# A change to a kernel

A Trainium2 kernel in raw Bass. Each change is traced through the code before it is run; then its result is given, and at the end why.

## The inputs

From the reference program:

~~~python
kernel_name = 'mk_hybrid_d2_jaxref_r8_81f2cd'
~~~

The reference program's inputs, by name, type and shape:

~~~text
L0_attn_a_x: float32 [32, 256, 128]
L0_attn_a_W_dq: float32 [32, 128]
L0_attn_a_W_uq: float32 [128, 32]
L0_attn_a_W_dkv: float32 [32, 128]
L0_attn_a_W_uk: float32 [128, 32]
L0_attn_a_W_uv: float32 [128, 32]
L0_attn_a_W_o: float32 [128, 128]
L0_attn_b_Wq: float32 [128, 128]
L0_attn_b_Wk: float32 [128, 128]
L0_attn_b_Wv: float32 [128, 128]
L0_attn_b_Wo: float32 [128, 128]
L0_ffn_gate_w: float32 [8, 128]
L0_ffn_w1: float32 [8, 128, 128]
L0_ffn_b1: float32 [8, 128]
L0_ffn_w2: float32 [8, 128, 128]
L0_ffn_b2: float32 [8, 128]
L0_ffn_w3: float32 [8, 128, 128]
L0_ffn_b3: float32 [8, 128]
L0_ffn_sw1: float32 [256, 128]
L0_ffn_sw2: float32 [256, 128]
L0_ffn_sw3: float32 [128, 256]
L1_attn_a_Wq: float32 [128, 1024]
L1_attn_a_Wk: float32 [128, 1024]
L1_attn_a_Wv: float32 [128, 1024]
L1_attn_a_Wo: float32 [1024, 128]
L1_attn_a_proj: float32 [64, 64]
L1_attn_b_Wq: float32 [128, 128]
L1_attn_b_Wk: float32 [128, 128]
L1_attn_b_Wv: float32 [128, 128]
L1_attn_b_Wb: float32 [128, 4]
L1_attn_b_conv_q_w: float32 [128, 4]
L1_attn_b_conv_k_w: float32 [128, 4]
L1_attn_b_conv_v_w: float32 [128, 4]
L1_attn_b_local_w: float32 [128, 7]
L1_attn_b_mid_w: float32 [128, 25]
L1_attn_b_r_w1: float32 [184, 368]
L1_attn_b_r_b1: float32 [368]
L1_attn_b_r_w2: float32 [368, 16]
L1_attn_b_r_b2: float32 [16]
L1_attn_b_mix_w: float32 [4, 32]
L1_attn_b_onorm_w: float32 [32]
L1_attn_b_Wo: float32 [128, 128]
L1_ffn_gate_w: float32 [128, 8]
L1_ffn_w1: float32 [8, 128, 512]
L1_ffn_w2: float32 [8, 512, 128]
~~~

## The kernel

This version passes the check below. Parts that the changes do not touch are left out, as marked.

~~~python
from contextlib import ExitStack
import numpy as np
import concourse.bass as bass
from concourse import mybir
F32 = mybir.dt.float32
BF16 = mybir.dt.bfloat16
ALU = mybir.AluOpType
ACT = mybir.ActivationFunctionType
AX = mybir.AxisListType
# ... lines 10 to 16 stand in the diff
    def __init__(self, sem, per, credit):
        self.sem, self.per, self.credit = sem, per, per if credit else 0
    def now(self, i, n=None):
        return i * self.per + (self.per if n is None else n) + self.credit
    def last(self, i, n=None):
        assert self.credit
        return i * self.per + (self.per if n is None else n)
class Stage:
    def __init__(self, nc, name):
        self.nc, self.name, self.ctx = nc, name, ExitStack()
        self.counters = []
    def __enter__(self):
        self.ctx.__enter__()
        return self
    def sb(self, name, shape, dt=F32):
        return self.ctx.enter_context(self.nc.sbuf_tensor(f"{self.name}_{name}", shape, dt))
    def ps(self, name, cols, dt=F32):
        return self.ctx.enter_context(self.nc.psum_tensor(f"{self.name}_{name}", [P, cols], dt))
    def semaphore(self, name, per, credit=False):
        s = Counter(self.ctx.enter_context(self.nc.semaphore(f"{self.name}_{name}")), per, credit)
        self.counters.append(s)
        return s
    def chain(self):
        return self.semaphore("vector_chain", 1)
    def give_credits(self, eng):
        for s in self.counters:
            if s.credit:
                eng.sem_inc(s.sem, s.credit)
# ... lines 45 to 51 left out
class Chain:
    def __init__(self, eng, counter):
        self.eng, self.sem, self.n = eng, counter.sem, 0
    def restart(self):
        self.eng.sem_clear(self.sem)
        self.n = 0
    def mark(self, ins):
        self.n += 1
        ins.then_inc(self.sem, 1)
        return self.n
    def need(self, n):
        self.eng.wait_ge(self.sem, n)
    def link(self, ins):
        self.need(self.mark(ins))
def const_table():
    p = np.arange(P)[:, None]
    f = np.arange(P)[None, :]
    parts = {
        "ident": (p == f),
        "neg_after": np.where(f > p, NEG, 0.0),
        "upto_f": (p <= f),
        "head_rows": ((p // 8) % 4 == np.arange(4)[None, :]),
# ... lines 74 to 78 left out
        "same_head8": (p // 8 == f // 8),
# ... lines 80 to 93 left out
    def c(self, name):
        a, b = CONST_AT[name]
        return self.consts[:, a:b]
def residual(sh, vec, c, i, y, done):
    x = sh.x[:, bass.ds(2 * i, 2), :]
    n = c.mark(vec.tensor_tensor(x, x, y, ALU.add))
    c.need(n)
    for k in range(2):
        ins = vec.bn_stats(sh.stats[:, bass.ds(2 * i + k, 1), :], sh.x[:, bass.ds(2 * i + k, 1), :])
    if done is not None:
        ins.then_inc(done.sem, 1)
def front_vector(sh, st, vec, ch, i, xhat):
    for k in range(2):
        ins = vec.tensor_scalar(xhat[:, k, :], sh.x[:, bass.ds(2 * i + k, 1), :],
                                sh.mean[:, bass.ds(2 * i + k, 1)], sh.rstd[:, bass.ds(2 * i + k, 1)],
                                ALU.subtract, ALU.mult)
    return ins
def finish_stats(sh, name):
    nc = sh.nc
    with Stage(nc, name) as st:
# ... lines 114 to 116 left out
        with nc.Block() as block:
            s, mean, rstd = sh.stats, sh.mean[:, 0:sh.tiles], sh.rstd[:, 0:sh.tiles]
            @block.vector
            def _(vec):
# ... lines 121 to 126 left out
                vec.scalar_tensor_tensor(var[:], var[:], 1.0 / D, dm[:], ALU.mult, ALU.add).then_inc(var_ready.sem, 1)
# ... lines 128 to 131 left out
            def _(act):
                act.wait_ge(var_ready.sem, 1)
                act.activation(var[:], var[:], ACT.Sqrt).then_inc(std_ready.sem, 1)
def latent_attention(sh, w):
    nc, NH, HS, L = sh.nc, 16, 8, 32
    SCALE = float(HS) ** -0.5
    NS = sh.seqs
    with Stage(nc, "latent") as st:
# ... lines 140 to 142 left out
        xhat, xT = st.sb("xhat", [P, 2, P]), st.sb("xT", [P, T])
        q_h, k_f = st.sb("q_h", [P, 4, T]), st.sb("k_f", [P, T])
        v_pad = st.sb("v_pad", [P, 2, NH * (P + HS)])
# ... lines 146 to 149 left out
        S = st.ps("scores", 2048)
        PT = st.ps("probsT_ps", 1024)
        FR = st.ps("front_ps", 512)
        O = st.ps("out_ps", 512)
        ch = st.chain()
        prep = st.semaphore("prep", 1)
        prep_sb = st.semaphore("prep_sb", 1)
        zeroed = st.semaphore("zeroed", 1)
        xhat_ready = st.semaphore("xhat_ready", 1)
        xT_ps, xT_sb = st.semaphore("xT_ps", 1), st.semaphore("xT_sb", 1)
        qk_ps, v_ps = st.semaphore("qk_ps", 1), st.semaphore("v_ps", 1)
        q_ready, k_ready, v_ready = (st.semaphore(n, 1) for n in ("q_ready", "k_ready", "v_ready"))
        scored = st.semaphore("scored", 6)
# ... lines 163 to 165 left out
        turned = st.semaphore("turned", 6, True)
        turned_sb = st.semaphore("turned_sb", 6, True)
        summed = st.semaphore("summed", 6, True)
        yT_sb, y_turned = st.semaphore("yT_sb", 1), st.semaphore("y_turned", 1)
        out_read = st.semaphore("out_read", 1, True)
        def unit(u):
            g, jp = u // 2, u % 2
# ... lines 173 to 176 left out
        def by_head(u, ap):
            g, jp = u // 2, u % 2
            rows = (0, 4) if g == 0 else (2 * g - 2, 2 * g)
            return ap.rearrange("p (j r) -> p j r", r=4)[:, 2 * jp:2 * jp + 2, rows[0]:rows[1]]
        with nc.Block() as block:
            @block.gpsimd
            def _(pool):
                st.give_credits(pool)
                pool.memset(v_pad[:], 0.0).then_inc(zeroed.sem, 1)
            @block.tensor
            def _(pe):
                def mm(out, lhsT, rhs):
                    return pe.matmul(out, lhsT, rhs, start=True, stop=True)
# ... lines 190 to 198 left out
                def turn_x():
                    for k in range(2):
                        ins = pe.transpose(FR[:, 128 * k:128 * k + 128], xhat[:, k, :], sh.c("ident"))
                    ins.then_inc(xT_ps.sem, 1)
                def project_qk():
                    mm(FR[:, 0:T], wq[:], xT[:])
                    mm(FR[:, T:2 * T], wk[:], xT[:]).then_inc(qk_ps.sem, 1)
                def project_v():
                    for k in range(2):
                        ins = mm(FR[:, 128 * k:128 * k + 128], xT[:, 128 * k:128 * k + 128], wv[:])
                    ins.then_inc(v_ps.sem, 1)
# ... lines 210 to 213 left out
                with pe.Fori(0, NS) as i:
                    def scores(u):
                        tq, heads = unit(u)
# ... lines 217 to 220 left out
                        for j, r, cols in heads:
                            c0, n = cols[0][1], 128 * len(cols)
# ... lines 223 to 235 left out
                    def values(u):
                        pe.wait_ge(turned_sb.sem, turned_sb.now(i, u + 1))
                        tq, heads = unit(u)
# ... lines 239 to 272 left out
            def _(act):
# ... lines 274 to 284 left out
                def take_x():
                    act.copy(xT[:], FR[:, 0:T]).then_inc(xT_sb.sem, 1)
# ... lines 287 to 329 left out
                        ins = vec.tensor_scalar(q_h[:, r, :], FR[:, 0:T], sh.c("head_rows")[:, r:r + 1], None, ALU.mult)
# ... lines 331 to 374 left out
def gate(sh, name, gate_w, logits, xT_all):
    nc, turns, K = sh.nc, sh.seqs // 4, 4
    with Stage(nc, name) as st:
        xhat, xT = st.sb("xhat", [P, 2, K, P]), st.sb("xT", [P, 2, K * P])
        XT = [st.ps(f"xT_ps{j}", 512) for j in range(2)]
        LG = [st.ps(f"logits_ps{j}", 512) for j in range(2)]
        xhat_ready = st.semaphore("xhat_ready", 2)
        turned, xT_sb = st.semaphore("turned", 2, True), st.semaphore("xT_sb", 2, True)
        scored, scored_sb = st.semaphore("scored", 2, True), st.semaphore("scored_sb", 2, True)
# ... lines 384 to 386 left out
            def _(pool):
                st.give_credits(pool)
                with pool.Fori(0, turns) as i:
                    for j in range(2):
                        pool.wait_ge(xT_sb.sem, xT_sb.now(i, j + 1))
                        if xT_all is not None:
                            pool.tensor_copy(xT_all[:, bass.ds(i * 1024 + 512 * j, 512)], xT[:, j, :]).then_inc(kept.sem, 1)
                        else:
                            pool.sem_inc(kept.sem, 1)
            @block.vector
            def _(vec):
                with vec.Fori(0, turns) as i:
                    for j in range(2):
                        vec.wait_ge(turned.sem, turned.last(i, j + 1))
                        for k in range(K):
                            t = 2 * K * i + K * j + k
                            ins = vec.tensor_scalar(xhat[:, j, k, :], sh.x[:, bass.ds(t, 1), :], sh.mean[:, bass.ds(t, 1)],
                                                    sh.rstd[:, bass.ds(t, 1)], ALU.subtract, ALU.mult)
                        ins.then_inc(xhat_ready.sem, 1)
# ... lines 406 to 431 left out
def softmax8(sh, name, logits, after=None):
    nc, n = sh.nc, sh.tiles
    with Stage(nc, name) as st:
        ch, shifted, expd = st.chain(), st.semaphore("shifted", 1), st.semaphore("expd", 1)
# ... lines 436 to 451 left out
            def _(act):
                act.wait_ge(shifted.sem, 1)
                act.activation(logits[:], logits[:], ACT.Exp).then_inc(expd.sem, 1)
def top2_ffn(sh, w, name):
    nc, NE, NS = sh.nc, 8, sh.seqs
    with ExitStack() as ctx:
# ... lines 458 to 483 left out
        with Stage(nc, name) as st:
# ... lines 485 to 489 left out
            GB, MB, Y = (st.ps(n, 512) for n in ("g_ps", "picked_ps", "y_ps"))
# ... lines 491 to 493 left out
            ready = st.semaphore("ready", 1)
# ... lines 495 to 503 left out
            out_ps, out_read = st.semaphore("out_ps", 1, True), st.semaphore("out_read", 1, True)
            with nc.Block() as block:
                @block.gpsimd
                def _(pool):
                    pool.memset(touch[:], 0.0)
                    pool.tensor_copy(identb[:], sh.c("ident")).then_inc(ready.sem, 1)
                    st.give_credits(pool)
                    with pool.Fori(0, NS // 2) as i:
                        pool.wait_ge(spread.sem, spread.last(i))
                        pool.tensor_copy(g[:], g_all[:, bass.ds(4 * i, 4), :])
                        pool.tensor_copy(picked[:], picked_all[:, bass.ds(4 * i, 4), :]).then_inc(staged.sem, 1)
                @block.tensor
                def _(pe):
                    pe.wait_ge(ready.sem, 1)
                    with pe.Fori(0, NS // 2) as i:
                        xT = xT_all[:, bass.ds(i * N2, N2)]
                        def prev(sig, m, n):
                            if m > 0:
                                pe.wait_ge(sig.sem, sig.now(i, m))
                            else:
                                pe.wait_ge(sig.sem, sig.last(i, m + n))
# ... lines 525 to 567 left out
                        pe.wait_ge(out_read.sem, out_read.last(i))
                        pe.wait_ge(x_taken.sem, x_taken.now(i, SH))
                        for k in range(4):
                            t = slice(128 * k, 128 * k + 128)
                            for s in range(2):
                                pe.matmul(Y[:, t], hz[:, s, t], w["B_sw3T"][:, 128 * s:128 * s + 128], start=(k == 0 and s == 0), stop=False,
                                          skip_group_check=True)
                        pe.wait_ge(total.sem, total.now(i))
                        for k in range(4):
                            t = slice(128 * k, 128 * k + 128)
                            ins = pe.matmul(Y[:, t], ysum[:, t], sh.c("ident"), start=False, stop=True, skip_group_check=True)
                        ins.then_inc(out_ps.sem, 1)
                @block.scalar
                def _(act):
                    act.wait_ge(ready.sem, 1)
                    with act.Fori(0, NS // 2) as i:
                        def masks(e):
                            act.wait_ge(spread.sem, spread.now(i, e + 1))
                            if e < 2:
                                act.wait_ge(x_taken.sem, x_taken.last(i))
# ... lines 588 to 591 left out
                        for n in range(STEPS):
                            e = n - SH
                            act.wait_ge(h_ps.sem, h_ps.now(i, n + 1))
                            if n < 2:
                                act.wait_ge(down.sem, down.last(i, NE - 1 + n))
# ... lines 597 to 605 left out
                def _(vec):
                    c = Chain(vec, ch)
                    with vec.Fori(0, NS // 2) as i:
                        c.restart()
                        vec.wait_ge(out_read.sem, out_read.last(i))
                        xT = xT_all[:, bass.ds(i * N2, N2)]
                        def scale(e):
                            vec.wait_ge(spread.sem, spread.now(i, e + 1))
                            vec.tensor_tensor(xs[:, (e + SH) % 4, :], xT, GB[:], ALU.mult).then_inc(scaled.sem, 1)
                        def third(e):
# ... lines 616 to 618 left out
                            vec.scalar_tensor_tensor(t1[:, e % 2, :], X[n % 2][:], w["B_b3T"][:, e:e + 1], picked_f[:, e % 2, :],
                                                     ALU.add, ALU.mult).then_inc(x_taken.sem, 1)
                        def second(e):
# ... lines 622 to 625 left out
                            vec.scalar_tensor_tensor(dst, H[n % 2][:], w["B_b2T"][:, e:e + 1], t1[:, e % 2, :],
                                                     ALU.add, ALU.mult).then_inc(d_taken.sem, 1)
                        scale(0)
                        vec.wait_ge(out_ps.sem, out_ps.last(i))
# ... lines 630 to 633 left out
                            scale(s + 1)
                        third(0)
                        for e in range(NE):
                            second(e)
                            if e + 3 < NE:
                                scale(e + 3)
                            if e + 1 < NE:
                                third(e + 1)
                            if e:
                                vec.wait_ge(d_taken.sem, d_taken.now(i, e + 1))
                                if e > 1:
                                    c.need(m)
                                ins = vec.tensor_tensor(ysum[:], ysum[:], y[:, e % 2, :], ALU.add)
                                if e < NE - 1:
                                    m = c.mark(ins)
                                else:
                                    ins.then_inc(total.sem, 1)
                        vec.wait_ge(out_ps.sem, out_ps.now(i))
                        for s in range(2):
                            residual(sh, vec, c, 2 * i + s, Y[:, T * s:T * s + T].rearrange("p (a b) -> p a b", a=2), out_read if s else None)
def top2_ffn_first(sh, w):
    top2_ffn(sh, w, "ffn_b")
def top2_ffn_second(sh, w):
    top2_ffn(sh, w, "ffn_d")
# ... lines 658 to 832 stand in the diff
    EPS = 1e-6
    V1 = HS + 1
    with Stage(nc, "large") as st:
        wqp, wkp = st.sb("wqp", [P, NH * HS]), st.sb("wkp", [P, NH * HS])
        xhat, xT = st.sb("xhat", [P, 2, P]), st.sb("xT", [P, T])
        e, neg, f = st.sb("e", [P, 2, 2 * T]), st.sb("neg", [P, 2, 2 * T]), st.sb("f", [P, 2, 2 * T])
        v1 = st.sb("v1", [P, 2, NH, V1])
        A, mask3 = st.sb("A", [P, 2, 2, 3 * P]), st.sb("mask3", [P, 3, P])
        den, y, yT = st.sb("den", [P, 2, 4]), st.sb("y", [P, 2, 2, 2, HS]), st.sb("yT", [P, 2, T])
        S = st.ps("scores", 2048)
        QK, O, YT, Y = (st.ps(n, 512) for n in ("qk_ps", "o_ps", "yT_ps", "y_ps"))
        ch = st.chain()
        ready = st.semaphore("ready", 1)
        prep, prep_sb = st.semaphore("prep", 1), st.semaphore("prep_sb", 1)
        xhat_ready = st.semaphore("xhat_ready", 1)
        xT_ps, xT_sb = st.semaphore("xT_ps", 1), st.semaphore("xT_sb", 1)
        v_ps, v_sb = st.semaphore("v_ps", 4), st.semaphore("v_sb", 4, True)
        qk_ps = st.semaphore("qk_ps", NU)
        neg_ready = st.semaphore("neg_ready", NU)
        elu_in, f_ready = st.semaphore("elu_in", NU), st.semaphore("f_ready", NU, True)
        scored, masked, summed = st.semaphore("scored", NU, True), st.semaphore("masked", NU, True), st.semaphore("summed", NU, True)
        y_ready, turned, turned_sb = st.semaphore("y_ready", NU, True), st.semaphore("turned", NU, True), st.semaphore("turned_sb", NU, True)
        projected = st.semaphore("projected", NU, True)
        out_read = st.semaphore("out_read", 1, True)
        with nc.Block() as block:
            def prev(eng, sig, i, m):
                if m > 0:
                    eng.wait_ge(sig.sem, sig.now(i, m))
                else:
                    eng.wait_ge(sig.sem, sig.last(i, m + sig.per))
            @block.gpsimd
            def _(pool):
                st.give_credits(pool)
                pool.memset(v1[:, :, :, HS:V1], 1.0)
                pool.memset(mask3[:, 1, :], 1.0)
                pool.tensor_copy(mask3[:, 0, :], sh.c("upto_f"))
                pool.tensor_copy(mask3[:, 2, :], sh.c("upto_f")).then_inc(ready.sem, 1)
            @block.tensor
            def _(pe):
                def mm(out, lhsT, rhs, start=True, stop=True, **k):
                    return pe.matmul(out, lhsT, rhs, start=start, stop=stop, **k)
                for n, wt in enumerate((w["E_wqT"], w["E_wkT"])):
                    for h in range(NH):
                        ins = mm(S[:, 1024 * n + HS * h:1024 * n + HS * h + HS], wt[:, P * h:P * h + P], w["E_proj"])
                ins.then_inc(prep.sem, 1)
                pe.wait_ge(prep_sb.sem, 1)
                pe.wait_ge(ready.sem, 1)
                def turn_x():
                    for k in range(2):
                        ins = pe.transpose(QK[:, 128 * k:128 * k + 128], xhat[:, k, :], sh.c("ident"))
                    ins.then_inc(xT_ps.sem, 1)
                def project(i, p):
                    prev(pe, f_ready, i, p)
                    c = slice(P * (p % NU), P * (p % NU) + P)
                    mm(QK[:, 0:T], wqp[:, c], xT[:])
                    mm(QK[:, T:2 * T], wkp[:, c], xT[:]).then_inc(qk_ps.sem, 1)
                pe.wait_ge(xhat_ready.sem, 1)
                turn_x()
                pe.wait_ge(xT_sb.sem, 1)
                project(0, 0)
                with pe.Fori(0, NS) as i:
                    def values_of(n):
                        if n >= 2:
                            pe.wait_ge(v_sb.sem, v_sb.now(i, n - 1))
                        else:
                            prev(pe, (y_ready, turned_sb)[n], i, 0)
                        mm((O, YT)[n % 2][:], xT[:, 128 * (n // 2):128 * (n // 2) + 128], w["E_wv"][:, 512 * (n % 2):512 * (n % 2) + 512]).then_inc(v_ps.sem, 1)
                    def scores(p):
                        pe.wait_ge(f_ready.sem, f_ready.now(i, p + 1))
                        prev(pe, masked, i, p - 1)
                        for a in range(2):
                            b, r = 1024 * (p % 2) + 512 * a, slice(64 * a, 64 * a + 64)
                            mm(S[:, b:b + 256], f[r, p % 2, T:T + 128], f[r, p % 2, 0:T])
                            ins = mm(S[:, b + 256:b + 384], f[r, p % 2, T + 128:2 * T], f[r, p % 2, 128:T])
                        ins.then_inc(scored.sem, 1)
                    def values(p):
                        pe.wait_ge(masked.sem, masked.now(i, p + 1))
                        if p == 0:
                            pe.wait_ge(v_sb.sem, v_sb.now(i))
                        prev(pe, y_ready, i, p)
                        for a in range(2):
                            h = 2 * p + a
                            mm(O[:, V1 * a:V1 * a + V1], A[:, p % 2, a, 0:128], v1[:, 0, h, :])
                            o = O[:, V1 * (2 + a):V1 * (2 + a) + V1]
                            mm(o, A[:, p % 2, a, 128:256], v1[:, 0, h, :], stop=False)
                            ins = mm(o, A[:, p % 2, a, 256:384], v1[:, 1, h, :], start=False)
                        ins.then_inc(summed.sem, 1)
                    def turn(p):
                        pe.wait_ge(y_ready.sem, y_ready.now(i, p + 1))
                        if p == 0:
                            pe.wait_ge(v_sb.sem, v_sb.now(i))
# ... lines 924 to 927 left out
                    def out_of(p):
                        pe.wait_ge(turned_sb.sem, turned_sb.now(i, p + 1))
                        if p == 0:
                            pe.wait_ge(out_read.sem, out_read.last(i))
# ... lines 932 to 937 left out
                    for p in range(NU + 3):
# ... lines 939 to 945 left out
                        if p == NU:
                            pe.wait_ge(f_ready.sem, f_ready.now(i))
                            pe.wait_ge(xhat_ready.sem, i + 2)
# ... lines 949 to 953 left out
                        if p == NU + 1:
                            pe.wait_ge(xT_sb.sem, i + 2)
# ... lines 956 to 959 left out
            def _(act):
                act.wait_ge(prep.sem, 1)
                act.copy(wqp[:], S[:, 0:1024])
                act.copy(wkp[:], S[:, 1024:2048]).then_inc(prep_sb.sem, 1)
                def take_x():
                    act.copy(xT[:], QK[:, 0:T]).then_inc(xT_sb.sem, 1)
                def elu_inputs(i, p):
                    act.wait_ge(qk_ps.sem, qk_ps.now(i, p + 1))
                    prev(act, f_ready, i, p - 1)
                    act.activation(neg[:, p % 2, :], QK[:], ACT.Relu, scale=-1.0).then_inc(neg_ready.sem, 1)
                    act.wait_ge(neg_ready.sem, neg_ready.now(i, p + 1))
                    act.activation(e[:, p % 2, :], neg[:, p % 2, :], ACT.Exp, scale=-1.0).then_inc(elu_in.sem, 1)
                act.wait_ge(xT_ps.sem, 1)
# ... lines 973 to 1000 left out
            def _(vec):
                c = Chain(vec, ch)
                def features(i, p):
                    vec.wait_ge(elu_in.sem, elu_in.now(i, p + 1))
                    prev(vec, scored, i, p - 1)
                    vec.scalar_tensor_tensor(f[:, p % 2, :], QK[:], 0.0, e[:, p % 2, :], ALU.max, ALU.add).then_inc(f_ready.sem, 1)
# ... lines 1007 to 1038 left out
def expert_choice_ffn(sh, w, name):
    nc, NE, NS = sh.nc, 8, sh.seqs
# ... lines 1041 to 1043 left out
    rows = min(16, NS) * NE
    groups = NS * NE // rows
    per_group = rows // NE
    with ExitStack() as ctx:
# ... lines 1048 to 1052 left out
        with Stage(nc, name + "_pick") as st:
# ... lines 1054 to 1058 left out
            ch, split = st.chain(), st.semaphore("split", 1)
            turned, turned_sb = st.semaphore("turned", 1), st.semaphore("turned_sb", 1)
# ... lines 1061 to 1064 left out
            with nc.Block() as block:
                @block.tensor
                def _(pe):
                    pe.wait_ge(split.sem, 1)
                    for g in range(groups):
                        for k in range(2):
                            c0 = g * T + 128 * k
# ... lines 1072 to 1074 left out
                    for g in range(groups):
                        for k in range(2):
                            c0 = (2 * g + k) * rows
# ... lines 1078 to 1080 left out
                def _(act):
                    act.wait_ge(turned.sem, 1)
                    act.copy(pT[:].rearrange("p g t -> p (g t)"), PT[0:rows, :]).then_inc(turned_sb.sem, 1)
                @block.vector
                def _(vec):
# ... lines 1086 to 1104 left out
                    for g in range(groups):
                        for k in range(2):
                            c0 = (2 * g + k) * rows
                            vec.tensor_copy(by_tile(slot_all, g, k), ST[:, c0:c0 + rows].rearrange("p (s e) -> p s e", e=NE))
        with Stage(nc, name) as st:
            xhat = st.sb("xhat", [P, 4, P])
# ... lines 1111 to 1117 left out
            Y = [st.ps("y0_ps", 512), st.ps("y1_ps", 512)]
            O = [st.ps("o0_ps", 512), st.ps("o1_ps", 512)]
# ... lines 1120 to 1124 left out
            turned, turned_sb = st.semaphore("turned", NE, True), st.semaphore("turned_sb", NE, True)
            scattered = st.semaphore("scattered", NE, True)
            rounded, out_read = st.semaphore("rounded", 1, True), st.semaphore("out_read", 1, True)
# ... lines 1128 to 1134 left out
                def _(pool):
                    st.give_credits(pool)
# ... lines 1137 to 1263 left out
def delta_rule_mixer(sh, w):
    nc, NH, HS, NS = sh.nc, 4, 32, sh.seqs
# ... lines 1266 to 1268 left out
    FLOOR, EPS = 0.01, 1e-5
    RC = [(0, 128), (128, 256), (256, RH)]
    LEVELS = (2, 4, 8, 16, 32, 64)
    with Stage(nc, "delta") as st:
# ... lines 1273 to 1276 left out
        prep, prep_sb, ready = (st.semaphore(n, 1) for n in ("prep", "prep_sb", "ready"))
        class Lane:
            def __init__(self, q):
                def sb(name, shape):
                    return st.sb(f"{name}{q}", shape)
# ... lines 1282 to 1284 left out
                self.xhat, self.xT = sb("xhat", [P, 2, P]), sb("xT", [P, TAPS - 1 + T])
# ... lines 1286 to 1292 left out
                self.A, self.At = sb("A", [P, 8 * P]), sb("At", [P, 8 * P])
# ... lines 1294 to 1310 left out
                self.out_read = sem("out_read", 1, True)
# ... lines 1312 to 1328 left out
        def heads(ap):
            return ap.rearrange("p k (h d) -> p (k h) d", h=NH)
# ... lines 1331 to 1363 left out
                def mm(out, lhsT, rhs, start=True, stop=True, **k):
                    return pe.matmul(out, lhsT, rhs, start=start, stop=stop, **k)
# ... lines 1366 to 1372 left out
                def turn_x(L):
                    for k in range(2):
                        ins = pe.transpose(L.B[2][:, col(k)], L.xhat[:, k, :], ident)
                    ins.then_inc(L.xT_ps.sem, 1)
# ... lines 1377 to 1518 left out
                def take_x(L):
                    act.copy(L.xT[:, TAPS - 1:TAPS - 1 + T], L.B[2][:, 0:T]).then_inc(L.xT_sb.sem, 1)
# ... lines 1521 to 1602 left out
                    ins = vec.tensor_scalar(diag[:, tau, :], sh.c("ident"), w["G_mid"][:, tau:tau + 1], None, ALU.mult)
# ... lines 1604 to 1647 left out
                            vec.tensor_tensor(mats(L.A[:, f]), four[:, :, 0:P], over("before", NH), ALU.mult)
                            vec.tensor_tensor(mats(L.Um[:, f]), four[:, :, P:2 * P], over("mT1", NH), ALU.mult)
                            vec.tensor_tensor(mats(L.At[:, f]), four[:, :, 2 * P:3 * P], over("upto_f", NH), ALU.mult).then_inc(L.gram_read.sem, 1)
                    for L in lanes:
                        vec.wait_ge(L.gram_read.sem, L.gram_read.now(i))
                        vec.tensor_tensor(mats(L.Um), mats(L.Um), over("ident", 8), ALU.add).then_inc(L.first_u.sem, 1)
# ... lines 1654 to 1792 left out
    sh = Shared()
    sh.nc, sh.seqs = nc, x_in.shape[0]
    sh.tiles = x_in.shape[0] * T // P
    with ExitStack() as ctx:
        def sb(name, shape, dt=F32):
            return ctx.enter_context(nc.sbuf_tensor(name, shape, dt))
        sh.x = sb("x", [P, sh.tiles + PAD, D])
        sh.stats = sb("stats", [P, sh.tiles, 6])
        sh.mean, sh.rstd = sb("mean", [P, sh.tiles + PAD]), sb("rstd", [P, sh.tiles + PAD])
        sh.consts = sb("consts", list(const_in.shape))
# ... lines 1803 to 1816 left out
                def _(sync):
                    for n in range(parts):
                        sync.dma_start(sh.x[:, n * step:(n + 1) * step, :], xv[:, n * step:(n + 1) * step, :]).then_inc(x_in_sb[n].sem, 16)
                @block.scalar
                def _(act):
                    act.dma_start(sh.consts[:], const_in).then_inc(weights_sb.sem, 16)
                    for k, a in weights_in.items():
                        act.dma_start(w[k][:], a).then_inc(weights_sb.sem, 16)
                    act.wait_ge(weights_sb.sem, 16 * (1 + len(w)))
                @block.vector
                def _(vec):
                    vec.memset(sh.x[:, sh.tiles:, :], 0.0)
                    vec.memset(sh.mean[:, sh.tiles:], 0.0)
                    vec.memset(sh.rstd[:, sh.tiles:], 0.0)
                    for n in range(parts):
                        vec.wait_ge(x_in_sb[n].sem, 16)
                        for t in range(n * step, (n + 1) * step):
                            vec.bn_stats(sh.stats[:, t, :], sh.x[:, t, :])
# ... lines 1835 to 1846 left out
                def _(sync):
                    sync.dma_start(out.rearrange("s (k p) d -> p (s k) d", p=P), sh.x[:, 0:sh.tiles, :]).then_inc(stored.sem, 16)
                    sync.wait_ge(stored.sem, 16)
# ... lines 1850 to 1867 left out
~~~

## The check

Each version is built for the chip and then run in the instruction-level simulator with its race detector on. The run must end, and the outputs must be finite and agree with the reference within bounds. A version can fail by a data race, a semaphore race, a deadlock, NaN or inf, wrong values, a read of memory that it has not written, or a refusal by the build. The simulator fills memory that was never written with NaN and refuses most reads of bytes that still belong to an earlier tile.

## Change 1, to the kernel above

~~~diff
--- before.py
+++ after.py
@@ -10,7 +10,7 @@
 P = 128
 D = 128
 T = 256
-PAD = 4
+PAD = 6
 LN_EPS = 1e-5
 NEG = -1e30
 class Counter:
@@ -658,175 +658,233 @@
 def linear_attention_small(sh, w):
     nc, NH, HS, NS = sh.nc, 16, 8, sh.seqs
     EPS = 1e-8
+    SLOT = 32
     with Stage(nc, "small") as st:
-        xhat, xT = st.sb("xhat", [P, 2, P]), st.sb("xT", [P, T])
-        e, f = st.sb("e", [P, 2 * T]), st.sb("f", [P, 2 * T])
-        neg = st.sb("neg", [P, 2 * T])
-        q_h, k_t = st.sb("q_h", [P, 4, T]), st.sb("k_t", [P, T])
-        v_pad, state = st.sb("v_pad", [P, 2, NH * (P + HS)]), st.sb("state", [P, P])
-        v_cols = v_pad[:].rearrange("p a (h s) -> p a h s", h=NH)[:, :, :, 0:HS]
-        A = st.sb("A", [P, 2, 1024])
+        xhat = st.sb("xhat", [P, 2, P])
+        xT = [st.sb(f"xT{s}", [P, T]) for s in range(2)]
+        f = [st.sb(f"f{s}", [P, 2 * T]) for s in range(2)]
+        q_h = [st.sb(f"q_h{s}", [P, 4, T]) for s in range(2)]
+        e, neg, k_t = st.sb("e", [P, 2 * T]), st.sb("neg", [P, 2 * T]), st.sb("k_t", [P, T])
+        v_pad, state = st.sb("v_pad", [P, 2, 4, 4 * (SLOT + HS)]), st.sb("state", [P, P])
+        v_cols = v_pad[:].rearrange("p a j (r s) -> p a (j r) s", r=4)[:, :, :, 0:HS]
+        A = [st.sb(f"A{k}", [P, NH, P]) for k in range(2)]
         upto_all, qk, den, y = st.sb("upto_all", [P, T]), st.sb("qk", [P, T]), st.sb("den", [P, T]), st.sb("y", [P, T])
         S = st.ps("scores", 2048)
         FR, QK, O, Y = (st.ps(n, 512) for n in ("front_ps", "qk_ps", "o_ps", "y_ps"))
         ch = st.chain()
-        ready, mask_ready = st.semaphore("ready", 1), st.semaphore("mask_ready", 1)
+        zeroed, mask_ready = st.semaphore("zeroed", 1), st.semaphore("mask_ready", 1)
         xhat_ready = st.semaphore("xhat_ready", 1)
-        xT_ps, xT_sb = st.semaphore("xT_ps", 1), st.semaphore("xT_sb", 1)
-        qk_ps, v_ps, v_sb = st.semaphore("qk_ps", 1), st.semaphore("v_ps", 1), st.semaphore("v_sb", 1)
-        neg_ready, elu_in, f_ready, q_ready = (st.semaphore(n, 1) for n in ("neg_ready", "elu_in", "f_ready", "q_ready"))
-        kt_ps, kt_sb = st.semaphore("kt_ps", 1), st.semaphore("kt_sb", 1)
+        xT_ps, xT_sb, qk_ps = st.semaphore("xT_ps", 1), st.semaphore("xT_sb", 1), st.semaphore("qk_ps", 1)
+        neg_ready, elu_in, f_ready, qh_ready = (st.semaphore(n, 1) for n in ("neg_ready", "elu_in", "f_ready", "qh_ready"))
+        kv_ps, v_sb, kt_sb = st.semaphore("kv_ps", 1), st.semaphore("v_sb", 1), st.semaphore("kt_sb", 1)
+        scored, summed = st.semaphore("scored", 2), st.semaphore("summed", 2)
+        masked_low, copied_high, masked_high = st.semaphore("masked_low", 2), st.semaphore("copied_high", 2), st.semaphore("masked_high", 2)
         state_ps, state_sb = st.semaphore("state_ps", 1), st.semaphore("state_sb", 1)
         den_ps, den_read = st.semaphore("den_ps", 1), st.semaphore("den_read", 1)
-        scored, masked, summed = st.semaphore("scored", 4), st.semaphore("masked", 4, True), st.semaphore("summed", 4, True)
-        y_ready, out_ps, out_read = st.semaphore("y_ready", 1, True), st.semaphore("out_ps", 1), st.semaphore("out_read", 1, True)
+        y_ready, out_ps, out_read = st.semaphore("y_ready", 1), st.semaphore("out_ps", 1), st.semaphore("out_read", 1)
+        def until(eng, counter, n, m=None):
+            count = counter.now(n, m)
+            if not isinstance(count, int) or count > 0:
+                eng.wait_ge(counter.sem, count)
+        def pairs(eng, seq):
+            seq(0, 0)
+            seq(1, 1)
+            if NS > 2:
+                with eng.Fori(1, NS // 2) as i:
+                    for s in range(2):
+                        seq(2 * i + s, s)
         with nc.Block() as block:
-            @block.gpsimd
-            def _(pool):
-                st.give_credits(pool)
-                pool.tensor_copy(upto_all[:, 0:P], sh.c("upto_f"))
-                pool.memset(upto_all[:, P:T], 1.0).then_inc(mask_ready.sem, 1)
-                pool.memset(v_pad[:], 0.0).then_inc(ready.sem, 1)
             @block.tensor
             def _(pe):
                 def mm(out, lhsT, rhs, start=True, stop=True, **k):
                     return pe.matmul(out, lhsT, rhs, start=start, stop=stop, **k)
-                def turn_x():
+                def turn_x(n):
+                    until(pe, xhat_ready, n)
                     for k in range(2):
                         ins = pe.transpose(FR[:, 128 * k:128 * k + 128], xhat[:, k, :], sh.c("ident"))
                     ins.then_inc(xT_ps.sem, 1)
-                def project_qk():
-                    mm(QK[:, 0:T], w["C_wqT"], xT[:])
-                    mm(QK[:, T:2 * T], w["C_wkT"], xT[:]).then_inc(qk_ps.sem, 1)
-                def project_v():
+                def project_qk(n, s):
+                    until(pe, xT_sb, n)
+                    mm(QK[:, 0:T], w["C_wqT"], xT[s][:])
+                    mm(QK[:, T:2 * T], w["C_wkT"], xT[s][:]).then_inc(qk_ps.sem, 1)
+                def scores(n, s, k):
+                    if k == 0:
+                        until(pe, qh_ready, n)
+                        until(pe, masked_low, n - 1, 2)
+                        until(pe, copied_high, n - 1, 2)
+                    else:
+                        until(pe, masked_low, n, 1)
+                        until(pe, copied_high, n, 1)
+                    t = slice(128 * k, 128 * k + 128)
+                    for j in range(4):
+                        rows = slice(32 * j, 32 * j + 32)
+                        ins = mm(S[:, 512 * j:512 * j + 512].rearrange("p (r t) -> p r t", r=4),
+                                 f[s][rows, T + 128 * k:T + 128 * k + 128], q_h[s][rows, :, t])
+                    ins.then_inc(scored.sem, 1)
+                def turn_k_project_v(n, s):
+                    until(pe, f_ready, n + 1)
                     for k in range(2):
-                        ins = mm(FR[:, T + 128 * k:T + 128 * k + 128], xT[:, 128 * k:128 * k + 128], w["C_wvT"])
-                    ins.then_inc(v_ps.sem, 1)
-                pe.wait_ge(xhat_ready.sem, 1)
-                turn_x()
-                pe.wait_ge(xT_sb.sem, 1)
-                project_qk()
-                project_v()
-                pe.wait_ge(mask_ready.sem, 1)
-                with pe.Fori(0, NS) as i:
-                    def scores(u):
-                        k, jp = u // 2, u % 2
-                        if u < 2:
-                            pe.wait_ge(masked.sem, masked.last(i, u + 3))
-                        else:
-                            pe.wait_ge(masked.sem, masked.now(i, u - 1))
-                        t = slice(128 * k, 128 * k + 128)
-                        for j in (2 * jp, 2 * jp + 1):
-                            for r in range(4):
-                                c0 = 512 * j + 128 * r
-                                ins = mm(S[:, c0:c0 + 128], f[32 * j:32 * j + 32, T + 128 * k:T + 128 * k + 128], q_h[32 * j:32 * j + 32, r, t])
-                        ins.then_inc(scored.sem, 1)
-                    def values(u):
-                        pe.wait_ge(masked.sem, masked.now(i, u + 1))
-                        k, jp = u // 2, u % 2
-                        if u == 0:
-                            pe.wait_ge(y_ready.sem, y_ready.last(i))
-                        if u == 2:
-                            mm(O[:, 128:256], state[:], f[:, 128:256], stop=False, skip_group_check=True)
-                        for b in range(8):
-                            h = 8 * jp + b
-                            ins = mm(O[:, 128 * k:128 * k + 128], v_pad[:, k, P * h:P * h + P], A[:, u % 2, 128 * b:128 * b + 128],
-                                     start=(h == 0 and k == 0), stop=(h == NH - 1), skip_group_check=True)
-                        ins.then_inc(summed.sem, 1)
-                    pe.wait_ge(f_ready.sem, f_ready.now(i))
+                        pe.transpose(QK[:, 128 * k:128 * k + 128], f[s][:, T + 128 * k:T + 128 * k + 128], sh.c("ident"))
                     for k in range(2):
-                        ins = pe.transpose(QK[:, 128 * k:128 * k + 128], f[:, T + 128 * k:T + 128 * k + 128], sh.c("ident"))
-                    ins.then_inc(kt_ps.sem, 1)
-                    pe.wait_ge(q_ready.sem, q_ready.now(i))
-                    scores(0)
-                    scores(1)
-                    pe.wait_ge(kt_sb.sem, kt_sb.now(i))
-                    pe.wait_ge(v_sb.sem, v_sb.now(i))
-                    mm(QK[:, 0:128], k_t[:, 0:128], v_cols[:, 0])
-                    mm(QK[:, T:T + 128], k_t[:, 0:128], upto_all[:, 0:128])
-                    mm(QK[:, T + 128:2 * T], k_t[:, 0:128], upto_all[:, 128:256], stop=False)
-                    mm(QK[:, T + 128:2 * T], k_t[:, 128:256], upto_all[:, 0:128], start=False).then_inc(state_ps.sem, 1)
-                    values(0)
-                    scores(2)
-                    values(1)
-                    scores(3)
-                    pe.wait_ge(state_sb.sem, state_sb.now(i))
-                    pe.wait_ge(out_read.sem, out_read.last(i))
-                    mm(Y[:, 0:T], sh.c("same_head8"), qk[:]).then_inc(den_ps.sem, 1)
-                    pe.wait_ge(xhat_ready.sem, i + 2)
-                    turn_x()
-                    values(2)
-                    pe.wait_ge(xT_sb.sem, i + 2)
-                    project_qk()
-                    values(3)
-                    project_v()
-                    pe.wait_ge(y_ready.sem, y_ready.now(i))
+                        ins = mm(QK[:, T + 128 * k:T + 128 * k + 128], xT[s][:, 128 * k:128 * k + 128], w["C_wvT"])
+                    ins.then_inc(kv_ps.sem, 1)
+                def project_out(n):
+                    until(pe, y_ready, n)
+                    until(pe, out_read, n - 1)
                     for k in range(2):
                         ins = mm(Y[:, 128 * k:128 * k + 128], y[:, 128 * k:128 * k + 128], w["C_woT"])
                     ins.then_inc(out_ps.sem, 1)
+                def sums(n):
+                    until(pe, kt_sb, n)
+                    until(pe, v_sb, n)
+                    until(pe, xT_sb, n + 2)
+                    until(pe, out_read, n - 1)
+                    until(pe, state_sb, n - 1)
+                    mm(FR[:, T:T + 128], k_t[:, 0:128], v_cols[:, 0])
+                    mm(Y[:, T:T + 128], k_t[:, 0:128], upto_all[:, 0:128])
+                    mm(Y[:, T + 128:2 * T], k_t[:, 0:128], upto_all[:, 128:256], stop=False)
+                    mm(Y[:, T + 128:2 * T], k_t[:, 128:256], upto_all[:, 0:128], start=False).then_inc(state_ps.sem, 1)
+                def denominators(n):
+                    until(pe, state_sb, n)
+                    mm(Y[:, T:2 * T], sh.c("same_head8"), qk[:]).then_inc(den_ps.sem, 1)
+                def values(n, s, k):
+                    until(pe, masked_low, n, k + 1)
+                    until(pe, masked_high, n, k + 1)
+                    if k == 0:
+                        until(pe, y_ready, n - 1)
+                        for j in range(4):
+                            mm(O[32 * j:32 * j + 32, 128:256], state[:, 32 * j:32 * j + 32], f[s][:, 128:256], stop=False, skip_group_check=True)
+                    for r in range(4):
+                        for j in range(4):
+                            ins = mm(O[32 * j:32 * j + 32, 128 * k:128 * k + 128], v_pad[:, k, j, 32 * r:32 * r + 32], A[k][:, 4 * j + r, :],
+                                     start=False, stop=(r == 3), skip_group_check=True)
+                    ins.then_inc(summed.sem, 1)
+                def seq(n, s):
+                    scores(n, s, 0)
+                    turn_k_project_v(n, s)
+                    turn_x(n + 2)
+                    if not isinstance(n, int) or n > 0:
+                        project_out(n - 1)
+                    scores(n, s, 1)
+                    sums(n)
+                    project_qk(n + 2, s)
+                    denominators(n)
+                    values(n, s, 0)
+                    values(n, s, 1)
+                turn_x(0)
+                project_qk(0, 0)
+                turn_x(1)
+                until(pe, f_ready, 0)
+                project_qk(1, 1)
+                pe.wait_ge(mask_ready.sem, 1)
+                pairs(pe, seq)
+                project_out(NS - 1)
             @block.scalar
             def _(act):
-                def take_x():
-                    act.copy(xT[:], FR[:, 0:T]).then_inc(xT_sb.sem, 1)
+                def take_x(n, s):
+                    until(act, xT_ps, n)
+                    act.copy(xT[s][:], FR[:, 0:T]).then_inc(xT_sb.sem, 1)
                 def elu_inputs(n):
-                    act.wait_ge(qk_ps.sem, n)
+                    until(act, qk_ps, n)
+                    until(act, f_ready, n - 1)
                     act.activation(neg[:], QK[:], ACT.Relu, scale=-1.0).then_inc(neg_ready.sem, 1)
-                    act.wait_ge(neg_ready.sem, n)
+                    until(act, neg_ready, n)
                     act.activation(e[:], neg[:], ACT.Exp, scale=-1.0).then_inc(elu_in.sem, 1)
-                act.wait_ge(xT_ps.sem, 1)
-                take_x()
+                def copy_high(n, k):
+                    until(act, scored, n, k + 1)
+                    until(act, summed, n - 1, k + 1)
+                    act.copy(A[k][:, 8:16, :], S[:, 1024:2048].rearrange("p (h t) -> p h t", h=8)).then_inc(copied_high.sem, 1)
+                def seq(n, s):
+                    copy_high(n, 0)
+                    until(act, kv_ps, n)
+                    until(act, state_ps, n - 1)
+                    act.copy(k_t[:], QK[:, 0:T]).then_inc(kt_sb.sem, 1)
+                    until(act, summed, n - 1)
+                    act.copy(v_cols, QK[:, T:2 * T].rearrange("p (a h d) -> p a h d", a=2, h=NH)).then_inc(v_sb.sem, 1)
+                    take_x(n + 2, s)
+                    copy_high(n, 1)
+                    elu_inputs(n + 2)
+                take_x(0, 0)
+                elu_inputs(0)
+                take_x(1, 1)
                 elu_inputs(1)
-                act.wait_ge(ready.sem, 1)
-                with act.Fori(0, NS) as i:
-                    act.wait_ge(v_ps.sem, v_ps.now(i))
-                    act.wait_ge(summed.sem, summed.last(i))
-                    act.copy(v_cols, FR[:, T:2 * T].rearrange("p (a h d) -> p a h d", a=2, h=NH)).then_inc(v_sb.sem, 1)
-                    act.wait_ge(kt_ps.sem, kt_ps.now(i))
-                    act.copy(k_t[:], QK[:, 0:T]).then_inc(kt_sb.sem, 1)
-                    act.wait_ge(xT_ps.sem, i + 2)
-                    take_x()
-                    act.wait_ge(f_ready.sem, f_ready.now(i))
-                    elu_inputs(i + 2)
+                act.wait_ge(zeroed.sem, 1)
+                pairs(act, seq)
+            @block.gpsimd
+            def _(pool):
+                def heads(n, s):
+                    pool.wait_ge(mask_ready.sem, 1)
+                    until(pool, f_ready, n)
+                    until(pool, scored, n - 2)
+                    for r in range(4):
+                        ins = pool.tensor_scalar(q_h[s][:, r, :], f[s][:, 0:T], sh.c("head_rows")[:, r:r + 1], None, ALU.mult)
+                    ins.then_inc(qh_ready.sem, 1)
+                def mask_high(n, k):
+                    pool.wait_ge(mask_ready.sem, 1)
+                    until(pool, copied_high, n, k + 1)
+                    pool.affine_select(A[k][:, 8:16, :], A[k][:, 8:16, :], [[0, 8], [1, P]], ALU.is_ge, 0.0, base=0,
+                                       channel_multiplier=-1).then_inc(masked_high.sem, 1)
+                def seq(n, s):
+                    mask_high(n, 0)
+                    mask_high(n, 1)
+                    heads(n + 2, s)
+                pool.tensor_copy(upto_all[:, 0:P], sh.c("upto_f"))
+                pool.memset(upto_all[:, P:T], 1.0).then_inc(mask_ready.sem, 1)
+                pool.memset(v_pad[:], 0.0).then_inc(zeroed.sem, 1)
+                heads(0, 0)
+                heads(1, 1)
+                pairs(pool, seq)
             @block.vector
             def _(vec):
                 c = Chain(vec, ch)
-                def features(n):
-                    vec.wait_ge(elu_in.sem, n)
-                    vec.scalar_tensor_tensor(f[:], QK[:], 0.0, e[:], ALU.max, ALU.add).then_inc(f_ready.sem, 1)
-                    vec.wait_ge(f_ready.sem, n)
-                    for r in range(4):
-                        ins = vec.tensor_scalar(q_h[:, r, :], f[:, 0:T], sh.c("head_rows")[:, r:r + 1], None, ALU.mult)
-                    ins.then_inc(q_ready.sem, 1)
-                front_vector(sh, st, vec, c, 0, xhat).then_inc(xhat_ready.sem, 1)
-                features(1)
-                with vec.Fori(0, NS) as i:
+                def normalize(n):
+                    until(vec, xT_ps, n - 1)
+                    front_vector(sh, st, vec, c, n, xhat).then_inc(xhat_ready.sem, 1)
+                def features(n, s):
+                    until(vec, elu_in, n)
+                    until(vec, summed, n - 2, 1)
+                    until(vec, scored, n - 2)
+                    until(vec, qh_ready, n - 2)
+                    vec.scalar_tensor_tensor(f[s][:], QK[:], 0.0, e[:], ALU.max, ALU.add).then_inc(f_ready.sem, 1)
+                def mask_low(n, k):
+                    until(vec, scored, n, k + 1)
+                    until(vec, summed, n - 1, k + 1)
+                    vec.tensor_tensor(A[k][:, 0:8, :], S[:, 0:1024].rearrange("p (h t) -> p h t", h=8),
+                                      sh.c("upto_f").unsqueeze(1).broadcast_to([P, 8, P]), ALU.mult).then_inc(masked_low.sem, 1)
+                def divide(n):
+                    until(vec, summed, n)
+                    until(vec, out_ps, n - 1)
+                    vec.tensor_tensor(y[:], O[:, 0:T], den[:], ALU.mult).then_inc(y_ready.sem, 1)
+                def add_back(n):
+                    until(vec, out_ps, n)
+                    residual(sh, vec, c, n, Y[:, 0:T].rearrange("p (a b) -> p a b", a=2), out_read)
+                def seq(n, s):
+                    later = not isinstance(n, int) or n > 0
+                    if later:
+                        divide(n - 1)
                     c.restart()
-                    vec.wait_ge(out_read.sem, out_read.last(i))
-                    for u in range(4):
-                        vec.wait_ge(scored.sem, scored.now(i, u + 1))
-                        if u < 2:
-                            vec.wait_ge(summed.sem, summed.last(i, u + 3))
-                        else:
-                            vec.wait_ge(summed.sem, summed.now(i, u - 1))
-                        vec.tensor_tensor(A[:, u % 2, :].rearrange("p (b t) -> p b t", b=8),
-                                          S[:, 1024 * (u % 2):1024 * (u % 2) + 1024].rearrange("p (b t) -> p b t", b=8),
-                                          sh.c("upto_f").unsqueeze(1).broadcast_to([P, 8, P]), ALU.mult).then_inc(masked.sem, 1)
-                        if u == 1:
-                            vec.wait_ge(state_ps.sem, state_ps.now(i))
-                            vec.tensor_tensor(state[:], QK[:, 0:P], sh.c("same_head8"), ALU.mult)
-                            vec.tensor_tensor(qk[:], QK[:, T:2 * T], f[:, 0:T], ALU.mult).then_inc(state_sb.sem, 1)
-                            vec.wait_ge(xT_ps.sem, xT_ps.now(i))
-                            front_vector(sh, st, vec, c, i + 1, xhat).then_inc(xhat_ready.sem, 1)
-                    vec.wait_ge(den_ps.sem, den_ps.now(i))
-                    c.link(vec.tensor_scalar(den[:], Y[:, 0:T], EPS, None, ALU.add))
-                    vec.reciprocal(den[:], den[:]).then_inc(den_read.sem, 1)
-                    vec.wait_ge(summed.sem, summed.now(i, 3))
-                    features(i + 2)
-                    vec.wait_ge(den_read.sem, den_read.now(i))
-                    vec.wait_ge(summed.sem, summed.now(i))
-                    vec.tensor_tensor(y[:], O[:, 0:T], den[:], ALU.mult).then_inc(y_ready.sem, 1)
-                    vec.wait_ge(out_ps.sem, out_ps.now(i))
-                    residual(sh, vec, c, i, Y[:, 0:T].rearrange("p (a b) -> p a b", a=2), out_read)
+                    mask_low(n, 0)
+                    if later:
+                        add_back(n - 1)
+                    mask_low(n, 1)
+                    until(vec, state_ps, n)
+                    vec.tensor_tensor(state[:], FR[:, T:T + 128], sh.c("same_head8"), ALU.mult)
+                    vec.tensor_tensor(qk[:], Y[:, T:2 * T], f[s][:, 0:T], ALU.mult).then_inc(state_sb.sem, 1)
+                    normalize(n + 3)
+                    until(vec, den_ps, n)
+                    m = c.mark(vec.tensor_scalar(den[:], Y[:, T:2 * T], EPS, None, ALU.add))
+                    c.need(m)
+                    c.link(vec.reciprocal(den[:], den[:]))
+                    vec.sem_inc(den_read.sem, 1)
+                    features(n + 2, s)
+                normalize(0)
+                normalize(1)
+                features(0, 0)
+                normalize(2)
+                features(1, 1)
+                pairs(vec, seq)
+                divide(NS - 1)
+                add_back(NS - 1)
 def linear_attention_large(sh, w):
     nc, NH, HS, NS = sh.nc, 16, 64, sh.seqs
     NU = NH // 2
~~~

### Trace

1. Hunks in order.
- `PAD` goes 4 to 6: columns of `sh.x`, `sh.mean`, `sh.rstd`, among others.
- Buffers: `xT`, `f`, `q_h` become pairs by sequence parity; `A` becomes two `[P, 16, 128]` tiles; `v_pad` becomes `[P, 2, 4, 160]`.
- Semaphores: no credits; new `qh_ready`, `kv_ps`, `masked_low`, `copied_high`, `masked_high`; `until` and `pairs` replace the `last` waits.
- PE: `seq(n, s)` with 512-wide scores, `O` written in 32-partition strips, sums moved to `FR` and `Y`.
- ACT: copies the upper half of the scores. Pool: masks that half and makes `q_h`. Vector: masks the lower half, divides and adds back one sequence late.

2. Padding. The vector calls `normalize(n + 3)`; at n = NS-1 this is sequence NS+2, tiles 2NS+4 and 2NS+5, hence `tiles+4` and `tiles+5`. PAD = 6 reaches `tiles+5`. Who writes them? `vec.memset(sh.x[:, sh.tiles:, :], 0.0)` and its twins for `mean` and `rstd` cover the whole tail. Not out of bounds.

3. `until` on first trips. With n = 0, `masked_low.now(-1, 2)` = -2+2 = 0, skipped; at n = 1 it is 2, both masks of sequence 0. `summed.now(n-2, 1)` is -3, -1, then 1 at n = 2. Inside `Fori(1, NS // 2)`, n = 2i+s begins at 2, so no count is negative. NS odd would be mishandled, but `top2_ffn` already loops `NS // 2`.

4. `v_pad` geometry. The row for one j is 4*40 = 160 columns, with values of head r at 40r..40r+7. Window `32 * r:32 * r + 32` puts them at offset 8r. The next head lies at 8r+40, outside; the previous one ends at 8r-32, at most -8. Output partition is 32j+8r+d, head 4j+r, matching `A[k][:, 4 * j + r, :]`. Zeros come from the memset under `zeroed`, which ACT awaits before writing `v_cols`, and PE reads after `v_sb`.

5. Scores. Output is 4x128 = 512 fp32, one bank per j; row tiles 32j therefore write different banks. Lower heads are banks 0 and 1, read by the vector; upper heads are banks 2 and 3, read by ACT. `scores(n, s, 1)` waits 2n+1 on both counters, `scores(n, s, 0)` waits 2n on both. No reader overlaps a PE write.

6. `O` accumulation: does `start=False` on every value matmul meet stale bits? At k = 0 the four state matmuls come first with the default `start=True`, each on partitions 32j..32j+31. The Trainium skill (PSUM page) says the flag clears the whole bank over the quadrants written. So columns 0:128 are clear in each quadrant, r = 0 overwrites, r = 1..3 add; columns 128:256 add onto the state product at k = 1. No other start touches `O` before `divide`, and `y_ready` n-1 is awaited first. Column strips at 0/32/64/96 are legal and may share a bank.

7. `state` at n = 0: `denominators(0)` waits `state_sb` = 1 before `values`, so it was written. Its rewrite at n follows `state_ps` n, which PE posts after `values(n-1)`; matmuls complete in order per the skill's tensor engine page.

8. `FR`. `turn_x(n+2)` writes 0:256 after `denominators(n-1)` saw `state_sb`. `sums` writes 256:384 only after `xT_sb` n+2, so ACT has finished reading. The vector then reads under `state_ps`. In the prologue, `project_qk(0, 0)` and `project_qk(1, 1)` await `xT_sb` before each following turn. Bank orderly.

9. `QK`. `project_qk(1, 1)` follows `f_ready` of 0; `turn_k_project_v(n)` follows `f_ready` n+1, which implies both ACT's Relu and the vector's read are done. `project_qk(n+2)` follows `kt_sb` and `v_sb` in `sums`.

10. `Y`. `project_out(n-1)` follows `y_ready` n-1; `divide` comes after `c.need(m)` on the den read of columns 256:512. `sums(n)` waits `out_read` n-1, so `add_back` has read 0:256. `denominators` follows `state_sb`, so `qk` is taken. The stop=False pair on 384:512 has no start between its two matmuls.

11. Double buffers. `features(n+2)` overwrites `f[s]` after `summed` 2n+1 (state matmul done), `scored` n and `qh_ready` n; the vector's own `qk` read raises `state_sb`, which PE awaits before it posts `den_ps` n, and the vector waits `den_ps` n first. `heads(n+2)` waits `scored` n before replacing `q_h[s]`. `take_x(n+2)` waits `xT_ps` n+2, which PE posts after `turn_k_project_v(n)`. `k_t` waits `state_ps` n-1 and `v_cols` waits `summed` n-1. `A[k]` waits `summed` n-1, k+1 on both writers, and Pool's in-place mask waits `copied_high`.

12. Pool operands. Only SBUF is touched. `affine_select` tests t - p >= 0, the same set as `upto_f`, with fill 0. The `qh_ready` increment sits on the last of four instructions; each core works in order on its own partitions, so completion on all eight covers the earlier ones.

13. Chain. A later `seq` marks 1 (residual), 2, 3 (den), each followed by its need, so `restart` clears a quiet semaphore. The closing `add_back(NS - 1)` marks 4 from a value of 3. `den_read` has no waiter. `den` is rewritten after `den_ps` n, which follows PE's `y_ready` n-1 wait.

14. Cycle hunt, n = 0: PE needs `qh_ready` 1 (prologue heads), `f_ready` 2 (prologue features), `xhat_ready` 3 from `normalize(2)`, which waits `xT_ps` 2 behind `features(0, 0)`. `scores(0, 0, 1)` needs `mask_low(0, 0)` and `copy_high(0, 0)`; `sums` needs ACT through `take_x(2)`. `values` needs `copy_high(0, 1)`, which is ahead of `elu_inputs(2)`. Pool reaches `heads(2)` after both masks. For middle n, `divide(n-1)` needs `summed` n-1 only from the past trip. Last trip: NS+1 is turned and projected, and `features(NS+1)` and `heads(NS+1)` have their inputs. No cycle.

15. Space: the stage grows by 3072 bytes per partition and `x` by 1024 plus 16; the total is not formable from printed lines, growth is small. PSUM is 4+4 banks.

16. Forecast: a pass. The riskiest access is the strip accumulation into `O`; the state matmuls with `start=True` at k = 0, behind `until(pe, y_ready, n - 1)`, close it. Residual doubt rests on builder acceptance of the column strips and Pool instructions.

Verdict before the run: it passes the check (chance of passing: 83 in 100).

### Result

The version passed the check.

## Why change 1 passed

A near version failed with a data race:

~~~text
PsumBankConflict: PSUM bank conflict (core 0): PE WRITE(small_front_ps) and the earlier Activation READ(small_front_ps) both use PSUM bank 4, partitions 0-31, and nothing orders them: the earlier instruction is Activation instruction #917 and engine PE is only synchronized with Activation instructions through #916.
Prior Instruction I-2338 : ACT TensorCopy wait:S[small_xT_ps]>=3 out=[dt.float32@small_xT0_set:[[256, 128], [1, 256]]] in=[dt.float32@small_front_ps_set:[[512, 128], [1, 256]]]  update:S[small_xT_sb]++1
[cut]
~~~

From that version to this one:

~~~diff
--- before.py
+++ after.py
@@ -668,5 +668,4 @@
         v_pad, state = st.sb("v_pad", [P, 2, 4, 4 * (SLOT + HS)]), st.sb("state", [P, P])
         v_cols = v_pad[:].rearrange("p a j (r s) -> p a (j r) s", r=4)[:, :, :, 0:HS]
-        v_flat = st.sb("v_flat", [P, P])
         A = [st.sb(f"A{k}", [P, NH, P]) for k in range(2)]
         upto_all, qk, den, y = st.sb("upto_all", [P, T]), st.sb("qk", [P, T]), st.sb("den", [P, T]), st.sb("y", [P, T])
@@ -739,7 +738,8 @@
                     until(pe, kt_sb, n)
                     until(pe, v_sb, n)
+                    until(pe, xT_sb, n + 2)
+                    until(pe, out_read, n - 1)
                     until(pe, state_sb, n - 1)
-                    until(pe, den_read, n - 1)
-                    mm(FR[:, T:T + 128], k_t[:, 0:128], v_flat[:])
+                    mm(FR[:, T:T + 128], k_t[:, 0:128], v_cols[:, 0])
                     mm(Y[:, T:T + 128], k_t[:, 0:128], upto_all[:, 0:128])
                     mm(Y[:, T + 128:2 * T], k_t[:, 0:128], upto_all[:, 128:256], stop=False)
@@ -801,5 +801,4 @@
                     act.copy(k_t[:], QK[:, 0:T]).then_inc(kt_sb.sem, 1)
                     until(act, summed, n - 1)
-                    act.copy(v_flat[:], QK[:, T:T + 128])
                     act.copy(v_cols, QK[:, T:2 * T].rearrange("p (a h d) -> p a h d", a=2, h=NH)).then_inc(v_sb.sem, 1)
                     take_x(n + 2, s)
@@ -815,4 +814,5 @@
             def _(pool):
                 def heads(n, s):
+                    pool.wait_ge(mask_ready.sem, 1)
                     until(pool, f_ready, n)
                     until(pool, scored, n - 2)
@@ -821,4 +821,5 @@
                     ins.then_inc(qh_ready.sem, 1)
                 def mask_high(n, k):
+                    pool.wait_ge(mask_ready.sem, 1)
                     until(pool, copied_high, n, k + 1)
                     pool.affine_select(A[k][:, 8:16, :], A[k][:, 8:16, :], [[0, 8], [1, P]], ALU.is_ge, 0.0, base=0,
~~~

The most fragile place is the `front_ps` bank. `take_x(n + 2, s)` makes ACT read `FR[:, 0:T]`, while `sums(n)` makes PE write `FR[:, T:T + 128]`. The columns are disjoint, but both lie in one 2 KiB bank. By the Trainium skill's PSUM page, two engines on the same bank and quadrant collide even at disjoint columns; the message applies the same rule.

On ACT's queue `take_x` comes directly after the `v_cols` copy that increments `v_sb`. So `until(pe, v_sb, n)` orders PE only up to that copy. The near version stopped there: its message says PE is synchronized "only" through Activation #916 while #917, waiting `S[small_xT_ps]>=3` and writing `small_xT0`, is unordered. That is `take_x(2, 0)` at n = 0. The PE half is cut from the message, so the matmul into `FR[:, T:T + 128]` is the likely partner; it is the first `FR` write in `seq(0, 0)` after `turn_x(2)`.

This version adds `until(pe, xT_sb, n + 2)`, a wait for 3 at n = 0, which `take_x(2, 0)` itself raises. The neighbouring `until(pe, out_read, n - 1)` gives the `Y` bank the like guard against `add_back(n - 1)`; no message shows that case, not run alone. What the chip does: not run.

The trace in hindsight. The forecast was right. Step 8 decided it: it tied the `FR` write at 256:384 to `xT_sb` n+2 and to ACT's finished read, exactly the order the near version lacked. Step 10 closed the like hazard in `Y` through `out_read`. Step 16 named the strip accumulation into `O` as riskiest; that is a judgement, and the near run broke in `FR` instead. Recounted: 3072 bytes of stage growth, 1024 plus 16 for the padding of `x`, `mean` and `rstd`, waits of 2n and 2n+1 for the scores, tiles+5 under PAD 6. The pass settles, for the build and simulator, the doubt over column strips and Pool instructions, and shows that the space fits, whose total step 15 could not form.

To carry over. When a matmul output moves into a PSUM bank that another engine still reads at other columns, check that PE's waits cover that read itself, not only the instruction queued before it.
